# A change to a kernel

A Trainium2 kernel in raw Bass. Each change is traced through the code before it is run; then its result is given, and at the end why.

## The inputs

From the reference program:

~~~python
kernel_name = 'mk_dlrm_tower_d1_rec_r8_f29b60'
~~~

The reference program's inputs, by name, type and shape:

~~~text
r_dense_features: float32 [2048, 128]
ids: int32 [2048, 26]
tbl_0: float32 [1000, 128]
tbl_1: float32 [125000, 128]
tbl_2: float32 [12500, 128]
tbl_3: float32 [1250, 128]
tbl_4: float32 [12500, 128]
tbl_5: float32 [1000, 128]
tbl_6: float32 [1250, 128]
tbl_7: float32 [1000, 128]
tbl_8: float32 [1000, 128]
tbl_9: float32 [1000, 128]
tbl_10: float32 [12500, 128]
tbl_11: float32 [1000, 128]
tbl_12: float32 [1250, 128]
tbl_13: float32 [1250, 128]
tbl_14: float32 [1250, 128]
tbl_15: float32 [1000, 128]
tbl_16: float32 [1000, 128]
tbl_17: float32 [12500, 128]
tbl_18: float32 [1250, 128]
tbl_19: float32 [1250, 128]
tbl_20: float32 [1000, 128]
tbl_21: float32 [1000, 128]
tbl_22: float32 [1250, 128]
tbl_23: float32 [1000, 128]
tbl_24: float32 [1250, 128]
tbl_25: float32 [12500, 128]
W_top1: float32 [607, 512]
b_top1: float32 [512]
W_top2: float32 [512, 256]
b_top2: float32 [256]
W_top3: float32 [256, 1]
~~~

## The kernel

This version passes the check below.

~~~python
from contextlib import ExitStack
import numpy as np
import concourse.bass as bass
from concourse import mybir
F32 = mybir.dt.float32
I32 = mybir.dt.int32
ALU = mybir.AluOpType
ACT = mybir.ActivationFunctionType
P = 128
TABLES = 26
N = TABLES + 1
B = 2048
TILE_COUNT = B // P
GROUP = 256
GROUPS = B // GROUP
TILES = GROUP // P
SLOTS = 2 * TILES
HALF = N // 2
UNITS = HALF + 1
CHUNKS = -(-UNITS // 4)
H1, H2 = 512, 256
H1_CHUNKS, H2_CHUNKS = H1 // P, H2 // P
BLOCK = 4
BLOCK_COLS = BLOCK * N
TILE_BLOCKS = P // BLOCK
GROUP_BLOCKS = GROUP // BLOCK
BANK_BLOCKS = 512 // BLOCK_COLS
ROUND_BLOCKS = 2 * BANK_BLOCKS
TILE_ROUNDS = TILE_BLOCKS // ROUND_BLOCKS
ROUNDS = TILES * TILE_ROUNDS
PER_BANK = 4
TILE_BANKS = -(-N // PER_BANK)
TRANSPOSE_USES = TILES * TILE_BANKS
MLP_USES = H1_CHUNKS + H2_CHUNKS + 1
WIDE = 32
def dlrm_tower(nc, dense, ids, tables, w1_dense, w1_again, w1_units, b1, w2, b2, w3, identity, late_rows, y):
    ctx = ExitStack()
    with ctx:
        def sb(name, shape, dtype):
            return ctx.enter_context(nc.sbuf_tensor(name, shape, dtype))
        def ps(name, shape):
            return ctx.enter_context(nc.psum_tensor(name, shape, F32))
        def sem(name):
            return ctx.enter_context(nc.semaphore(name))
        identity_sb = sb("identity_sb", [P, P], F32)
        late_sb = sb("late_sb", [P, HALF], I32)
        w1d_sb = sb("w1d_sb", [P, H1], F32)
        w1a_sb = sb("w1a_sb", [P, H1], F32)
        w1u_sb = sb("w1u_sb", [P, CHUNKS, H1], F32)
        w2_sb = sb("w2_sb", [P, H1_CHUNKS, H2], F32)
        w3_sb = sb("w3_sb", [P, H2_CHUNKS], F32)
        b1_sb = sb("b1_sb", [P, H1_CHUNKS], F32)
        b2_sb = sb("b2_sb", [P, H2_CHUNKS], F32)
        ids_sb = sb("ids_sb", [P, SLOTS, TABLES], I32)
        rows = sb("rows", [P, SLOTS, N, P], F32)
        embed_t = sb("embed_t", [P, SLOTS, P, WIDE], F32)
        units = sb("units", [P, UNITS, GROUP_BLOCKS], F32)
        packed = sb("packed", [P, CHUNKS, BLOCK, GROUP_BLOCKS], F32)
        hidden1 = sb("hidden1", [P, H1_CHUNKS, GROUP], F32)
        hidden2 = sb("hidden2", [P, H2_CHUNKS, GROUP], F32)
        y_sb = sb("y_sb", [1, B], F32)
        transpose_ps = ps("transpose_ps", [P, 2, PER_BANK, P])
        gram_ps = ps("gram_ps", [P, 4, 512])
        mlp_ps = ps("mlp_ps", [P, 2, 512])
        weights_loaded = sem("weights_loaded")
        const_loaded = sem("const_loaded")
        ids_loaded = [sem(f"ids_loaded{i}") for i in range(SLOTS)]
        gathered = [sem(f"gathered{i}") for i in range(SLOTS)]
        dense_loaded = [sem(f"dense_loaded{i}") for i in range(SLOTS)]
        padding_zeroed = sem("padding_zeroed")
        w1_summed = sem("w1_summed")
        gathers_begun = sem("gathers_begun")
        rounds_begun = sem("rounds_begun")
        transposed = sem("transposed")
        embed_even = sem("embed_even")
        embed_odd = sem("embed_odd")
        gram_ready = sem("gram_ready")
        late_copied = sem("late_copied")
        early_copied = sem("early_copied")
        units_packed = sem("units_packed")
        mlp_ready = sem("mlp_ready")
        mlp_copied = sem("mlp_copied")
        y_stored = sem("y_stored")
        PACK_DMAS = 16
        GATHERS = 16 * TABLES
        def features(u):
            return range(PER_BANK * u, min(N, PER_BANK * (u + 1)))
        def gram_slot(i):
            b = 2 * (i % 2)
            return gram_ps[:, b:b + 2, 0:BANK_BLOCKS * BLOCK_COLS].rearrange("p a (q s m) -> p a q s m", s=BLOCK, m=N)
        def unit_slot(s, r, first, last):
            at = units[32 * s:32 * s + 32, first:last, r * ROUND_BLOCKS:(r + 1) * ROUND_BLOCKS]
            return at.rearrange("p k (a q) -> p a q k", a=2)
        block = ctx.enter_context(nc.Block())
        @block.sync
        def _(sp):
            def load_tile(i, slot, first):
                t = SLOTS * i + slot
                if not first:
                    sp.wait_ge(gathered[slot], GATHERS * i)
                    sp.wait_ge(transposed, TILE_BANKS * (SLOTS * (i - 1) + slot + 1))
                sp.dma_start(ids_sb[:, slot, :], ids[bass.ds(t * P, P), :]).then_inc(ids_loaded[slot], 16)
                sp.dma_start(rows[:, slot, 0, :], dense[bass.ds(t * P, P), :]).then_inc(dense_loaded[slot], 16)
            def pack(g):
                sp.wait_ge(early_copied, ROUNDS * (g + 1))
                for s in range(BLOCK):
                    for j in range(4):
                        some = len(range(j, UNITS, 4))
                        sp.dma_start(packed[32 * j:32 * j + 32, 0:some, s, :],
                                     units[32 * s:32 * s + 32, j:UNITS:4, :]).then_inc(units_packed, 16)
            for slot in range(SLOTS):
                load_tile(0, slot, True)
            sp.dma_start(identity_sb[:, :], identity).then_inc(const_loaded, 16)
            sp.dma_start(late_sb[:, :], late_rows).then_inc(const_loaded, 16)
            sp.dma_start(w1d_sb[:, :], w1_dense).then_inc(weights_loaded, 16)
            sp.dma_start(w1a_sb[:, :], w1_again).then_inc(weights_loaded, 16)
            sp.dma_start(w1u_sb[:, 0:CHUNKS - 1, :],
                         w1_units[0:(CHUNKS - 1) * P, :].rearrange("(c p) h -> p c h", p=P)).then_inc(weights_loaded, 16)
            sp.dma_start(w1u_sb[0:64, CHUNKS - 1, :], w1_units[(CHUNKS - 1) * P:, :]).then_inc(weights_loaded, 16)
            sp.dma_start(b1_sb[:, :], b1).then_inc(weights_loaded, 16)
            sp.dma_start(w2_sb[:, :, :], w2.rearrange("(c p) h -> p c h", p=P)).then_inc(weights_loaded, 16)
            sp.dma_start(b2_sb[:, :], b2).then_inc(weights_loaded, 16)
            sp.dma_start(w3_sb[:, :], w3).then_inc(weights_loaded, 16)
            with sp.Fori(0, GROUPS // 2 - 1) as i:
                for half in range(2):
                    for slot in range(half * TILES, (half + 1) * TILES):
                        load_tile(i + 1, slot, False)
                    pack(2 * i + half)
            pack(GROUPS - 2)
            pack(GROUPS - 1)
            sp.wait_ge(mlp_copied, MLP_USES * GROUPS + 1)
            sp.dma_start(y.rearrange("(a b) c -> a (b c)", a=1), y_sb[0:1, :]).then_inc(y_stored, 16)
            sp.wait_ge(y_stored, 16)
        @block.gpsimd
        def _(pool):
            def gather(i, slot):
                pool.wait_ge(ids_loaded[slot], 16 * (i + 1))
                pool.sem_inc(gathers_begun, 1)
                for f in range(TABLES):
                    nc.gpsimd.indirect_dma_start(
                        rows[:, slot, 1 + f, :], None, tables[f],
                        bass.IndirectOffsetOnAxis(ids_sb[:, slot, f:f + 1], 0)).then_inc(gathered[slot], 16)
            with pool.Fori(0, TILE_COUNT // SLOTS) as i:
                for slot in range(SLOTS):
                    gather(i, slot)
        def copy_transposes(copy, t2, u, buf):
            f = features(u)
            bank = (t2 * TILE_BANKS + u) % 2
            out = embed_t[:, buf * TILES + t2, :, f[0]:f[-1] + 1].rearrange("p b n -> p n b")
            return copy(out, transpose_ps[:, bank, 0:len(f), :])
        @block.scalar
        def _(act):
            def embed_copies(g, buf):
                for v in range(TRANSPOSE_USES // 2):
                    use = 2 * v
                    act.wait_ge(transposed, TRANSPOSE_USES * g + use + 1)
                    copy_transposes(nc.scalar.copy, use // TILE_BANKS, use % TILE_BANKS, buf).then_inc(embed_even, 1)
            def mlp_copies(g):
                for m in range(MLP_USES):
                    act.wait_ge(mlp_ready, MLP_USES * g + m + 1)
                    src = mlp_ps[:, m % 2, 0:GROUP]
                    if m < H1_CHUNKS:
                        nc.scalar.activation(hidden1[:, m, :], src, ACT.Relu, bias=b1_sb[:, m:m + 1]).then_inc(mlp_copied, 1)
                    elif m < H1_CHUNKS + H2_CHUNKS:
                        c = m - H1_CHUNKS
                        nc.scalar.activation(hidden2[:, c, :], src, ACT.Relu, bias=b2_sb[:, c:c + 1]).then_inc(mlp_copied, 1)
                    else:
                        out = y_sb[0:1, bass.ds(g * GROUP, GROUP)].rearrange("p (q s) -> p s q", s=BLOCK)
                        nc.scalar.copy(out, src[0:1, :].rearrange("p (s q) -> p s q", s=BLOCK)).then_inc(mlp_copied, 1)
            def late_columns(g):
                for r in range(ROUNDS):
                    act.wait_ge(gram_ready, ROUNDS * g + r + 1)
                    for s in range(BLOCK):
                        last = nc.scalar.copy(unit_slot(s, r, 0, UNITS),
                                              gram_slot(r)[32 * s:32 * s + 32, :, :, s, HALF:N])
                    last.then_inc(late_copied, 1)
            act.sem_inc(mlp_copied, 1)
            act.wait_ge(weights_loaded, 16 * 8)
            embed_copies(0, 0)
            late_columns(0)
            with act.Fori(0, GROUPS // 2 - 1) as i:
                for half in range(2):
                    g = 2 * i + 1 + half
                    embed_copies(g, 1 - half)
                    mlp_copies(g - 1)
                    late_columns(g)
            embed_copies(GROUPS - 1, 1)
            mlp_copies(GROUPS - 2)
            late_columns(GROUPS - 1)
            mlp_copies(GROUPS - 1)
        @block.vector
        def _(dve):
            def embed_copies(g, buf):
                for v in range(TRANSPOSE_USES // 2):
                    use = 2 * v + 1
                    dve.wait_ge(transposed, TRANSPOSE_USES * g + use + 1)
                    copy_transposes(nc.vector.tensor_copy, use // TILE_BANKS, use % TILE_BANKS, buf).then_inc(embed_odd, 1)
            def early_columns(g):
                for r in range(ROUNDS):
                    dve.wait_ge(late_copied, ROUNDS * g + r + 1)
                    dve.sem_inc(rounds_begun, 1)
                    for s in range(BLOCK):
                        rows_taken = late_sb[32 * s:32 * s + 32, None, None, :].to_broadcast([32, 2, BANK_BLOCKS, HALF])
                        last = nc.vector.copy_predicated(unit_slot(s, r, 1, UNITS), rows_taken,
                                                         gram_slot(r)[32 * s:32 * s + 32, :, :, s, 0:HALF])
                    last.then_inc(early_copied, 1)
            dve.wait_ge(const_loaded, 32)
            for slot in range(SLOTS):
                last = nc.vector.memset(embed_t[:, slot, :, N:WIDE], 0.0)
            last.then_inc(padding_zeroed, 1)
            embed_copies(0, 0)
            dve.wait_ge(weights_loaded, 16 * 8)
            nc.vector.tensor_tensor(w1d_sb[:, :], w1d_sb[:, :], w1a_sb[:, :], ALU.add).then_inc(w1_summed, 1)
            early_columns(0)
            with dve.Fori(0, GROUPS // 2 - 1) as i:
                for half in range(2):
                    g = 2 * i + 1 + half
                    embed_copies(g, 1 - half)
                    early_columns(g)
            embed_copies(GROUPS - 1, 1)
            early_columns(GROUPS - 1)
        @block.tensor
        def _(pe):
            def transposes(pair, buf, first):
                g = 2 * pair + buf
                for t2 in range(TILES):
                    slot = buf * TILES + t2
                    pe.wait_ge(dense_loaded[slot], 16 * (pair + 1))
                    pe.wait_ge(gathered[slot], GATHERS * (pair + 1))
                    for u in range(TILE_BANKS):
                        use = t2 * TILE_BANKS + u
                        if not (first and use < 2):
                            pe.wait_ge((embed_even, embed_odd)[use % 2], TRANSPOSE_USES // 2 * g + use // 2)
                        for i, f in enumerate(features(u)):
                            last = nc.tensor.transpose(transpose_ps[:, use % 2, i, :], rows[:, slot, f, :], identity_sb[:, :])
                        last.then_inc(transposed, 1)
            def grams(g, buf, first):
                for r in range(ROUNDS):
                    if r % TILE_ROUNDS == 0:
                        done = (r // TILE_ROUNDS + 1) * TILE_BANKS
                        pe.wait_ge(embed_even, TRANSPOSE_USES // 2 * g + (done + 1) // 2)
                        pe.wait_ge(embed_odd, TRANSPOSE_USES // 2 * g + done // 2)
                    if not (first and r < 2):
                        pe.wait_ge(early_copied, ROUNDS * g + r - 1)
                    slot = buf * TILES + r // TILE_ROUNDS
                    for i in range(ROUND_BLOCKS):
                        b = (r % TILE_ROUNDS) * ROUND_BLOCKS + i
                        at = (i % BANK_BLOCKS) * BLOCK_COLS
                        last = nc.tensor.matmul(gram_ps[:, 2 * (r % 2) + i // BANK_BLOCKS, at:at + BLOCK_COLS],
                                                embed_t[:, slot, b * BLOCK:(b + 1) * BLOCK, :],
                                                embed_t[:, slot, b * BLOCK:(b + 1) * BLOCK, 0:N],
                                                start=True, stop=True)
                    last.then_inc(gram_ready, 1)
            def dense_columns(buf):
                whole = embed_t[:, buf * TILES:(buf + 1) * TILES, :, 0]
                return whole.rearrange("p t (q s) -> p s t q", s=BLOCK)
            def mlp(g, buf):
                pe.wait_ge(units_packed, 16 * PACK_DMAS * (g + 1))
                for m in range(MLP_USES):
                    out = mlp_ps[:, m % 2, 0:GROUP]
                    need = {H1_CHUNKS: H1_CHUNKS, H1_CHUNKS + H2_CHUNKS: H1_CHUNKS + H2_CHUNKS}.get(m, max(m - 1, 0))
                    pe.wait_ge(mlp_copied, MLP_USES * g + need + 1)
                    if m < H1_CHUNKS:
                        h = slice(m * P, (m + 1) * P)
                        for c in range(CHUNKS):
                            k = P if c < CHUNKS - 1 else 64
                            nc.tensor.matmul(out, w1u_sb[0:k, c, h], packed[0:k, c, :, :], start=(c == 0), stop=False)
                        last = nc.tensor.matmul(out, w1d_sb[:, h], dense_columns(buf), start=False, stop=True)
                    elif m < H1_CHUNKS + H2_CHUNKS:
                        h = slice((m - H1_CHUNKS) * P, (m - H1_CHUNKS + 1) * P)
                        for c in range(H1_CHUNKS):
                            last = nc.tensor.matmul(out, w2_sb[:, c, h], hidden1[:, c, :], start=(c == 0), stop=(c == H1_CHUNKS - 1))
                    else:
                        for c in range(H2_CHUNKS):
                            last = nc.tensor.matmul(out[0:1, :], w3_sb[:, c:c + 1], hidden2[:, c, :],
                                                    start=(c == 0), stop=(c == H2_CHUNKS - 1))
                    last.then_inc(mlp_ready, 1)
            pe.wait_ge(const_loaded, 32)
            transposes(0, 0, True)
            pe.wait_ge(padding_zeroed, 1)
            grams(0, 0, True)
            pe.wait_ge(w1_summed, 1)
            pe.wait_ge(weights_loaded, 16 * 8)
            with pe.Fori(0, GROUPS // 2 - 1) as i:
                for half in range(2):
                    g, buf = 2 * i + 1 + half, 1 - half
                    transposes(i + half, buf, False)
                    mlp(g - 1, 1 - buf)
                    grams(g, buf, False)
            transposes(GROUPS // 2 - 1, 1, False)
            mlp(GROUPS - 2, 0)
            grams(GROUPS - 1, 1, False)
            mlp(GROUPS - 1, 1)
def unit_rows():
    def pair(i, j):
        i, j = min(i, j), max(i, j)
        return P + i * N - i * (i + 1) // 2 + (j - i - 1)
    seen, rows = set(), -np.ones((UNITS, 32), int)
    for k in range(UNITS):
        for n in range(N):
            m = k - 1 if k and k <= n < k + HALF else HALF + k
            if n != m and pair(n, m) not in seen:
                seen.add(pair(n, m))
                rows[k, n] = pair(n, m)
    assert len(seen) == N * (N - 1) // 2
    return rows.reshape(-1)
def by_partition(x):
    return np.ascontiguousarray(x.reshape(-1, P).T)
def kernel(**inputs):
    import concourse.bacc as bacc
    from concourse.bass_utils import run_bass_kernel_spmd
    a = {name: np.asarray(x) for name, x in inputs.items()}
    pairs = P + N * (N - 1) // 2
    w1 = a["W_top1"]
    where = unit_rows()
    w1_units = np.zeros((UNITS * 32, H1), w1.dtype)
    w1_units[where >= 0] = w1[where[where >= 0]]
    late = np.zeros((BLOCK, 32, HALF), np.int32)
    for k in range(1, UNITS):
        late[:, k:k + HALF, k - 1] = 1
    given = {
        "dense": a["r_dense_features"], "ids": a["ids"],
        **{f"table{f}": a[f"tbl_{f}"] for f in range(TABLES)},
        "w1_dense": np.ascontiguousarray(w1[0:P]), "w1_again": np.ascontiguousarray(w1[pairs:]), "w1_units": w1_units,
        "b1": by_partition(a["b_top1"]), "w2": a["W_top2"], "b2": by_partition(a["b_top2"]), "w3": by_partition(a["W_top3"]),
        "identity": np.eye(P, dtype=np.float32), "late_rows": late.reshape(P, HALF),
    }
    nc = bacc.Bacc("TRN2", target_bir_lowering=False, num_devices=1)
    aps = {n: nc.dram_tensor(n, x.shape, mybir.dt.from_np(x.dtype), kind="ExternalInput").ap() for n, x in given.items()}
    y = nc.dram_tensor("y", (B, 1), F32, kind="ExternalOutput").ap()
    tables = [aps.pop(f"table{f}") for f in range(TABLES)]
    dlrm_tower(nc, tables=tables, y=y, **aps)
    result = run_bass_kernel_spmd(nc, [given], core_ids=[0])
    return result.results[0]["y"]
~~~

## The check

Each version is built for the chip and then run in the instruction-level simulator with its race detector on. The run must end, and the outputs must be finite and agree with the reference within bounds. A version can fail by a data race, a semaphore race, a deadlock, NaN or inf, wrong values, a read of memory that it has not written, or a refusal by the build. The simulator fills memory that was never written with NaN and refuses most reads of bytes that still belong to an earlier tile.

## Change 1, to the kernel above

~~~diff
--- before.py
+++ after.py
@@ -3,6 +3,7 @@
 import concourse.bass as bass
 from concourse import mybir
 F32 = mybir.dt.float32
+F32R = mybir.dt.float32r
 I32 = mybir.dt.int32
 ALU = mybir.AluOpType
 ACT = mybir.ActivationFunctionType
@@ -10,6 +11,17 @@
 TABLES = 26
 N = TABLES + 1
 B = 2048
+HOT_ROWS = 1000
+HOT = 7
+ROWS = [1000, 125000, 12500, 1250, 12500, 1000, 1250, 1000, 1000, 1000, 12500, 1000, 1250, 1250, 1250, 1000, 1000,
+        12500, 1250, 1250, 1000, 1000, 1250, 1000, 1250, 12500]
+HOT_TABLES = [f for f in range(TABLES) if ROWS[f] == HOT_ROWS][:HOT]
+GATHERED_TABLES = [f for f in range(TABLES) if f not in HOT_TABLES]
+GATHERED = len(GATHERED_TABLES)
+FEATURES = [0] + [1 + f for f in GATHERED_TABLES + HOT_TABLES]
+HOT_FEATURE = 1 + GATHERED
+HOT_P = 125
+HOT_STEPS = HOT_ROWS // HOT_P
 TILE_COUNT = B // P
 GROUP = 256
 GROUPS = B // GROUP
@@ -25,15 +37,16 @@
 TILE_BLOCKS = P // BLOCK
 GROUP_BLOCKS = GROUP // BLOCK
 BANK_BLOCKS = 512 // BLOCK_COLS
-ROUND_BLOCKS = 2 * BANK_BLOCKS
+ROUND_BLOCKS = BANK_BLOCKS
 TILE_ROUNDS = TILE_BLOCKS // ROUND_BLOCKS
 ROUNDS = TILES * TILE_ROUNDS
 PER_BANK = 4
-TILE_BANKS = -(-N // PER_BANK)
+TILE_BANKS = -(-HOT_FEATURE // PER_BANK)
 TRANSPOSE_USES = TILES * TILE_BANKS
+HOT_AFTER = [[7 - 2 * i for i in reversed(range(HOT // 2))], [7 - 2 * i for i in reversed(range(HOT - HOT // 2))]]
 MLP_USES = H1_CHUNKS + H2_CHUNKS + 1
 WIDE = 32
-def dlrm_tower(nc, dense, ids, tables, w1_dense, w1_again, w1_units, b1, w2, b2, w3, identity, late_rows, y):
+def dlrm_tower(nc, dense, ids, hot_ids, row_numbers, tables, w1_dense, w1_again, w1_units, b1, w2, b2, w3, identity, late_rows, y):
     ctx = ExitStack()
     with ctx:
         def sb(name, shape, dtype):
@@ -52,21 +65,41 @@
         b1_sb = sb("b1_sb", [P, H1_CHUNKS], F32)
         b2_sb = sb("b2_sb", [P, H2_CHUNKS], F32)
         ids_sb = sb("ids_sb", [P, SLOTS, TABLES], I32)
-        rows = sb("rows", [P, SLOTS, N, P], F32)
+        rows = sb("rows", [P, TILES, HOT_FEATURE, P], F32)
+        hot_ids_sb = sb("hot_ids_sb", [P, B], F32R)
+        selector = sb("selector", [P, HOT, HOT_P], F32R)
+        row_numbers_sb = sb("row_numbers_sb", [HOT_P, HOT_STEPS], F32)
+        table_hi = sb("table_hi", [HOT_P, HOT, HOT_STEPS, P], F32R)
+        table_lo = sb("table_lo", [HOT_P, HOT, HOT_STEPS, P], F32R)
+        one_hot = sb("one_hot", [HOT_P, 2, HOT_STEPS, GROUP], F32R)
         embed_t = sb("embed_t", [P, SLOTS, P, WIDE], F32)
         units = sb("units", [P, UNITS, GROUP_BLOCKS], F32)
         packed = sb("packed", [P, CHUNKS, BLOCK, GROUP_BLOCKS], F32)
         hidden1 = sb("hidden1", [P, H1_CHUNKS, GROUP], F32)
         hidden2 = sb("hidden2", [P, H2_CHUNKS, GROUP], F32)
         y_sb = sb("y_sb", [1, B], F32)
+        raw_tables = [packed[0:HOT_P].rearrange("p c s q -> p (c s q)").rearrange("p (j d) -> p j d", d=P),
+                      hidden1[0:HOT_P].rearrange("p c b -> p (c b)").rearrange("p (j d) -> p j d", d=P)]
         transpose_ps = ps("transpose_ps", [P, 2, PER_BANK, P])
-        gram_ps = ps("gram_ps", [P, 4, 512])
+        gram_ps = ps("gram_ps", [P, 2, 512])
+        hot_ids_ps = ps("hot_ids_ps", [P, 512])
+        hot_ps = ps("hot_ps", [P, 512])
         mlp_ps = ps("mlp_ps", [P, 2, 512])
         weights_loaded = sem("weights_loaded")
         const_loaded = sem("const_loaded")
         ids_loaded = [sem(f"ids_loaded{i}") for i in range(SLOTS)]
-        gathered = [sem(f"gathered{i}") for i in range(SLOTS)]
-        dense_loaded = [sem(f"dense_loaded{i}") for i in range(SLOTS)]
+        gathered = [[sem(f"gathered{i}_{u}") for u in range(TILE_BANKS)] for i in range(TILES)]
+        dense_loaded = [sem(f"dense_loaded{i}") for i in range(TILES)]
+        raw_loaded = [sem(f"raw_loaded{i}") for i in range(2)]
+        hi_split = sem("hi_split")
+        lo_split = sem("lo_split")
+        hot_ids_zeroed = sem("hot_ids_zeroed")
+        hot_ids_loaded = sem("hot_ids_loaded")
+        selector_ready = sem("selector_ready")
+        hot_ids_ready = sem("hot_ids_ready")
+        one_hot_ready = sem("one_hot_ready")
+        hot_ready = sem("hot_ready")
+        hot_copied = sem("hot_copied")
         padding_zeroed = sem("padding_zeroed")
         w1_summed = sem("w1_summed")
         gathers_begun = sem("gathers_begun")
@@ -82,25 +115,27 @@
         mlp_copied = sem("mlp_copied")
         y_stored = sem("y_stored")
         PACK_DMAS = 16
-        GATHERS = 16 * TABLES
         def features(u):
-            return range(PER_BANK * u, min(N, PER_BANK * (u + 1)))
+            return range(PER_BANK * u, min(HOT_FEATURE, PER_BANK * (u + 1)))
+        def gathers(u):
+            return [f for f in features(u) if f > 0]
         def gram_slot(i):
-            b = 2 * (i % 2)
-            return gram_ps[:, b:b + 2, 0:BANK_BLOCKS * BLOCK_COLS].rearrange("p a (q s m) -> p a q s m", s=BLOCK, m=N)
+            return gram_ps[:, i % 2, 0:BANK_BLOCKS * BLOCK_COLS].rearrange("p (q s m) -> p q s m", s=BLOCK, m=N)
         def unit_slot(s, r, first, last):
             at = units[32 * s:32 * s + 32, first:last, r * ROUND_BLOCKS:(r + 1) * ROUND_BLOCKS]
-            return at.rearrange("p k (a q) -> p a q k", a=2)
+            return at.rearrange("p k q -> p q k")
         block = ctx.enter_context(nc.Block())
         @block.sync
         def _(sp):
-            def load_tile(i, slot, first):
-                t = SLOTS * i + slot
-                if not first:
-                    sp.wait_ge(gathered[slot], GATHERS * i)
-                    sp.wait_ge(transposed, TILE_BANKS * (SLOTS * (i - 1) + slot + 1))
+            def load_ids(t, slot):
                 sp.dma_start(ids_sb[:, slot, :], ids[bass.ds(t * P, P), :]).then_inc(ids_loaded[slot], 16)
-                sp.dma_start(rows[:, slot, 0, :], dense[bass.ds(t * P, P), :]).then_inc(dense_loaded[slot], 16)
+            def load_dense(t, t2):
+                sp.dma_start(rows[:, t2, 0, :], dense[bass.ds(t * P, P), :]).then_inc(dense_loaded[t2], 16)
+            def load_hot_table(k):
+                if k >= 2:
+                    sp.wait_ge(lo_split, k - 1)
+                sp.dma_start(raw_tables[k % 2], tables[HOT_TABLES[k]].rearrange("(p j) d -> p j d", p=HOT_P)).then_inc(
+                    raw_loaded[k % 2], 16)
             def pack(g):
                 sp.wait_ge(early_copied, ROUNDS * (g + 1))
                 for s in range(BLOCK):
@@ -108,10 +143,18 @@
                         some = len(range(j, UNITS, 4))
                         sp.dma_start(packed[32 * j:32 * j + 32, 0:some, s, :],
                                      units[32 * s:32 * s + 32, j:UNITS:4, :]).then_inc(units_packed, 16)
-            for slot in range(SLOTS):
-                load_tile(0, slot, True)
+            load_ids(0, 0)
             sp.dma_start(identity_sb[:, :], identity).then_inc(const_loaded, 16)
+            sp.dma_start(row_numbers_sb[:, :], row_numbers).then_inc(const_loaded, 16)
+            load_hot_table(0)
+            load_hot_table(1)
+            for slot in range(1, SLOTS):
+                load_ids(slot, slot)
+            for t2 in range(TILES):
+                load_dense(t2, t2)
             sp.dma_start(late_sb[:, :], late_rows).then_inc(const_loaded, 16)
+            for k in range(2, HOT):
+                load_hot_table(k)
             sp.dma_start(w1d_sb[:, :], w1_dense).then_inc(weights_loaded, 16)
             sp.dma_start(w1a_sb[:, :], w1_again).then_inc(weights_loaded, 16)
             sp.dma_start(w1u_sb[:, 0:CHUNKS - 1, :],
@@ -123,9 +166,15 @@
             sp.dma_start(w3_sb[:, :], w3).then_inc(weights_loaded, 16)
             with sp.Fori(0, GROUPS // 2 - 1) as i:
                 for half in range(2):
-                    for slot in range(half * TILES, (half + 1) * TILES):
-                        load_tile(i + 1, slot, False)
-                    pack(2 * i + half)
+                    g = 2 * i + half
+                    for t2 in range(TILES):
+                        sp.wait_ge(transposed, TRANSPOSE_USES * g + TILE_BANKS * (t2 + 1))
+                        load_dense(TILES * (g + 1) + t2, t2)
+                        load_ids(TILES * (g + 2) + t2, half * TILES + t2)
+                    pack(g)
+            for t2 in range(TILES):
+                sp.wait_ge(transposed, TRANSPOSE_USES * (GROUPS - 2) + TILE_BANKS * (t2 + 1))
+                load_dense(TILES * (GROUPS - 1) + t2, t2)
             pack(GROUPS - 2)
             pack(GROUPS - 1)
             sp.wait_ge(mlp_copied, MLP_USES * GROUPS + 1)
@@ -133,16 +182,26 @@
             sp.wait_ge(y_stored, 16)
         @block.gpsimd
         def _(pool):
-            def gather(i, slot):
+            def gather(i, slot, first):
+                t2 = slot % TILES
                 pool.wait_ge(ids_loaded[slot], 16 * (i + 1))
-                pool.sem_inc(gathers_begun, 1)
-                for f in range(TABLES):
-                    nc.gpsimd.indirect_dma_start(
-                        rows[:, slot, 1 + f, :], None, tables[f],
-                        bass.IndirectOffsetOnAxis(ids_sb[:, slot, f:f + 1], 0)).then_inc(gathered[slot], 16)
-            with pool.Fori(0, TILE_COUNT // SLOTS) as i:
+                for u in range(TILE_BANKS):
+                    if not first:
+                        pool.wait_ge(transposed, TILE_BANKS * (SLOTS * i + slot - TILES) + u + 1)
+                        pool.sem_inc(gathers_begun, 1)
+                    for f in gathers(u):
+                        table = GATHERED_TABLES[f - 1]
+                        nc.gpsimd.indirect_dma_start(
+                            rows[:, t2, f, :], None, tables[table],
+                            bass.IndirectOffsetOnAxis(ids_sb[:, slot, table:table + 1], 0)).then_inc(gathered[t2][u], 16)
+            gather(0, 0, True)
+            pool.wait_ge(hot_ids_zeroed, 1)
+            nc.gpsimd.dma_start(hot_ids_sb[0:HOT, :], hot_ids).then_inc(hot_ids_loaded, 16)
+            for slot in range(1, SLOTS):
+                gather(0, slot, slot < TILES)
+            with pool.Fori(1, TILE_COUNT // SLOTS) as i:
                 for slot in range(SLOTS):
-                    gather(i, slot)
+                    gather(i, slot, False)
         def copy_transposes(copy, t2, u, buf):
             f = features(u)
             bank = (t2 * TILE_BANKS + u) % 2
@@ -150,9 +209,10 @@
             return copy(out, transpose_ps[:, bank, 0:len(f), :])
         @block.scalar
         def _(act):
-            def embed_copies(g, buf):
-                for v in range(TRANSPOSE_USES // 2):
-                    use = 2 * v
+            def embed_copies(g, buf, t2):
+                for use in range(t2 * TILE_BANKS, (t2 + 1) * TILE_BANKS):
+                    if use % 2:
+                        continue
                     act.wait_ge(transposed, TRANSPOSE_USES * g + use + 1)
                     copy_transposes(nc.scalar.copy, use // TILE_BANKS, use % TILE_BANKS, buf).then_inc(embed_even, 1)
             def mlp_copies(g):
@@ -167,90 +227,142 @@
                     else:
                         out = y_sb[0:1, bass.ds(g * GROUP, GROUP)].rearrange("p (q s) -> p s q", s=BLOCK)
                         nc.scalar.copy(out, src[0:1, :].rearrange("p (s q) -> p s q", s=BLOCK)).then_inc(mlp_copied, 1)
-            def late_columns(g):
-                for r in range(ROUNDS):
-                    act.wait_ge(gram_ready, ROUNDS * g + r + 1)
-                    for s in range(BLOCK):
-                        last = nc.scalar.copy(unit_slot(s, r, 0, UNITS),
-                                              gram_slot(r)[32 * s:32 * s + 32, :, :, s, HALF:N])
-                    last.then_inc(late_copied, 1)
+            def late_columns(g, r):
+                act.wait_ge(gram_ready, ROUNDS * g + r + 1)
+                for s in range(BLOCK):
+                    last = nc.scalar.copy(unit_slot(s, r, 0, UNITS), gram_slot(r)[32 * s:32 * s + 32, :, s, HALF:N])
+                last.then_inc(late_copied, 1)
+            def hot_copy(g, k, buf):
+                act.wait_ge(hot_ready, HOT * g + k + 1)
+                out = embed_t[:, buf * TILES:(buf + 1) * TILES, :, HOT_FEATURE + k]
+                nc.scalar.copy(out, hot_ps[:, 0:GROUP].rearrange("p (t b) -> p t b", t=TILES)).then_inc(hot_copied, 1)
+            def group(g, buf, mlp_before, hot_next):
+                hot = iter(range(HOT))
+                for t2 in range(TILES):
+                    embed_copies(g, buf, t2)
+                    for r in range(TILE_ROUNDS):
+                        late_columns(g, t2 * TILE_ROUNDS + r)
+                        if hot_next and r in HOT_AFTER[t2]:
+                            hot_copy(g + 1, next(hot), 1 - buf)
+                    if mlp_before and t2 == 0:
+                        mlp_copies(g - 1)
             act.sem_inc(mlp_copied, 1)
+            for k in range(HOT):
+                act.wait_ge(raw_loaded[k % 2], 16 * (k // 2 + 1))
+                nc.scalar.copy(table_hi[:, k], raw_tables[k % 2]).then_inc(hi_split, 1)
+                hot_copy(0, k, 0)
+            group(0, 0, False, True)
             act.wait_ge(weights_loaded, 16 * 8)
-            embed_copies(0, 0)
-            late_columns(0)
             with act.Fori(0, GROUPS // 2 - 1) as i:
                 for half in range(2):
-                    g = 2 * i + 1 + half
-                    embed_copies(g, 1 - half)
-                    mlp_copies(g - 1)
-                    late_columns(g)
-            embed_copies(GROUPS - 1, 1)
-            mlp_copies(GROUPS - 2)
-            late_columns(GROUPS - 1)
+                    group(2 * i + 1 + half, 1 - half, True, True)
+            group(GROUPS - 1, 1, True, False)
             mlp_copies(GROUPS - 1)
         @block.vector
         def _(dve):
-            def embed_copies(g, buf):
-                for v in range(TRANSPOSE_USES // 2):
-                    use = 2 * v + 1
+            def embed_copies(g, buf, t2):
+                for use in range(t2 * TILE_BANKS, (t2 + 1) * TILE_BANKS):
+                    if use % 2 == 0:
+                        continue
                     dve.wait_ge(transposed, TRANSPOSE_USES * g + use + 1)
                     copy_transposes(nc.vector.tensor_copy, use // TILE_BANKS, use % TILE_BANKS, buf).then_inc(embed_odd, 1)
-            def early_columns(g):
-                for r in range(ROUNDS):
-                    dve.wait_ge(late_copied, ROUNDS * g + r + 1)
-                    dve.sem_inc(rounds_begun, 1)
-                    for s in range(BLOCK):
-                        rows_taken = late_sb[32 * s:32 * s + 32, None, None, :].to_broadcast([32, 2, BANK_BLOCKS, HALF])
-                        last = nc.vector.copy_predicated(unit_slot(s, r, 1, UNITS), rows_taken,
-                                                         gram_slot(r)[32 * s:32 * s + 32, :, :, s, 0:HALF])
-                    last.then_inc(early_copied, 1)
-            dve.wait_ge(const_loaded, 32)
+            def early_columns(g, r):
+                dve.wait_ge(late_copied, ROUNDS * g + r + 1)
+                dve.sem_inc(rounds_begun, 1)
+                for s in range(BLOCK):
+                    rows_taken = late_sb[32 * s:32 * s + 32, None, :].to_broadcast([32, BANK_BLOCKS, HALF])
+                    last = nc.vector.copy_predicated(unit_slot(s, r, 1, UNITS), rows_taken,
+                                                     gram_slot(r)[32 * s:32 * s + 32, :, s, 0:HALF])
+                last.then_inc(early_copied, 1)
+            def make_one_hot(g, k, buf, first):
+                i = HOT * g + k
+                if not first:
+                    dve.wait_ge(hot_ready, i - 1)
+                dve.wait_ge(hot_ids_ready, i + 1)
+                ids_over = hot_ids_ps[0:HOT_P, None, 0:GROUP].to_broadcast([HOT_P, HOT_STEPS, GROUP])
+                numbers_over = row_numbers_sb[:, :, None].to_broadcast([HOT_P, HOT_STEPS, GROUP])
+                nc.vector.tensor_tensor(one_hot[:, (HOT * buf + k) % 2], ids_over, numbers_over, ALU.is_equal).then_inc(
+                    one_hot_ready, 1)
+            def group(g, buf, hot_next):
+                hot = iter(range(1, HOT))
+                for t2 in range(TILES):
+                    embed_copies(g, buf, t2)
+                    if hot_next and t2 == 0:
+                        make_one_hot(g + 1, 0, 1 - buf, False)
+                    for r in range(TILE_ROUNDS):
+                        early_columns(g, t2 * TILE_ROUNDS + r)
+                        if hot_next and r in HOT_AFTER[t2]:
+                            for k in [k for k in [next(hot, HOT)] if k < HOT]:
+                                make_one_hot(g + 1, k, 1 - buf, False)
+            nc.vector.memset(hot_ids_sb[:, :].bitcast(F32), 0.0).then_inc(hot_ids_zeroed, 1)
+            dve.wait_ge(const_loaded, 16 * 3)
+            nc.vector.tensor_copy(selector[:, :, :], identity_sb[:, 0:HOT, None].to_broadcast([P, HOT, HOT_P])).then_inc(
+                selector_ready, 1)
             for slot in range(SLOTS):
                 last = nc.vector.memset(embed_t[:, slot, :, N:WIDE], 0.0)
             last.then_inc(padding_zeroed, 1)
-            embed_copies(0, 0)
+            make_one_hot(0, 0, 0, True)
+            for k in range(HOT):
+                dve.wait_ge(hi_split, k + 1)
+                nc.vector.tensor_tensor(table_lo[:, k], raw_tables[k % 2], table_hi[:, k].bitcast(F32),
+                                        ALU.subtract).then_inc(lo_split, 1)
+                if k + 1 < HOT:
+                    make_one_hot(0, k + 1, 0, k == 0)
+            group(0, 0, True)
             dve.wait_ge(weights_loaded, 16 * 8)
             nc.vector.tensor_tensor(w1d_sb[:, :], w1d_sb[:, :], w1a_sb[:, :], ALU.add).then_inc(w1_summed, 1)
-            early_columns(0)
             with dve.Fori(0, GROUPS // 2 - 1) as i:
-                for half in range(2):
-                    g = 2 * i + 1 + half
-                    embed_copies(g, 1 - half)
-                    early_columns(g)
-            embed_copies(GROUPS - 1, 1)
-            early_columns(GROUPS - 1)
+                group(2 * i + 1, 1, True)
+                group(2 * i + 2, 0, True)
+            group(GROUPS - 1, 1, False)
         @block.tensor
         def _(pe):
-            def transposes(pair, buf, first):
-                g = 2 * pair + buf
-                for t2 in range(TILES):
-                    slot = buf * TILES + t2
-                    pe.wait_ge(dense_loaded[slot], 16 * (pair + 1))
-                    pe.wait_ge(gathered[slot], GATHERS * (pair + 1))
-                    for u in range(TILE_BANKS):
-                        use = t2 * TILE_BANKS + u
-                        if not (first and use < 2):
-                            pe.wait_ge((embed_even, embed_odd)[use % 2], TRANSPOSE_USES // 2 * g + use // 2)
-                        for i, f in enumerate(features(u)):
-                            last = nc.tensor.transpose(transpose_ps[:, use % 2, i, :], rows[:, slot, f, :], identity_sb[:, :])
-                        last.then_inc(transposed, 1)
-            def grams(g, buf, first):
-                for r in range(ROUNDS):
+            def transposes(g, t2, first):
+                pe.wait_ge(dense_loaded[t2], 16 * (g + 1))
+                for u in range(TILE_BANKS):
+                    use = t2 * TILE_BANKS + u
+                    pe.wait_ge(gathered[t2][u], 16 * len(gathers(u)) * (g + 1))
+                    if not (first and use < 2):
+                        pe.wait_ge((embed_even, embed_odd)[use % 2], TRANSPOSE_USES // 2 * g + use // 2)
+                    for i, f in enumerate(features(u)):
+                        last = nc.tensor.transpose(transpose_ps[:, use % 2, i, :], rows[:, t2, f, :], identity_sb[:, :])
+                    last.then_inc(transposed, 1)
+            def broadcast_ids(g, k):
+                nc.tensor.matmul(hot_ids_ps[0:HOT_P, 0:GROUP], selector[:, k, :], hot_ids_sb[:, bass.ds(g * GROUP, GROUP)],
+                                 start=True, stop=True).then_inc(hot_ids_ready, 1)
+            def look_up(g, k, buf, first=False):
+                i = HOT * g + k
+                pe.wait_ge(one_hot_ready, i + 1)
+                if k + 1 < HOT:
+                    broadcast_ids(g, k + 1)
+                if not first:
+                    pe.wait_ge(hot_copied, i)
+                parts = [(table, j) for j in range(HOT_STEPS) for table in (table_hi, table_lo)]
+                for table, j in parts:
+                    last = nc.tensor.matmul(hot_ps[:, 0:GROUP], table[:, k, j, :], one_hot[:, (HOT * buf + k) % 2, j, :],
+                                            start=(j == 0 and table is table_hi),
+                                            stop=(j == HOT_STEPS - 1 and table is table_lo))
+                last.then_inc(hot_ready, 1)
+            def grams(g, t2, buf, first, hot):
+                for r in range(t2 * TILE_ROUNDS, (t2 + 1) * TILE_ROUNDS):
                     if r % TILE_ROUNDS == 0:
-                        done = (r // TILE_ROUNDS + 1) * TILE_BANKS
+                        done = (t2 + 1) * TILE_BANKS
                         pe.wait_ge(embed_even, TRANSPOSE_USES // 2 * g + (done + 1) // 2)
                         pe.wait_ge(embed_odd, TRANSPOSE_USES // 2 * g + done // 2)
+                        pe.wait_ge(hot_copied, HOT * (g + 1))
                     if not (first and r < 2):
                         pe.wait_ge(early_copied, ROUNDS * g + r - 1)
-                    slot = buf * TILES + r // TILE_ROUNDS
+                    slot = buf * TILES + t2
                     for i in range(ROUND_BLOCKS):
                         b = (r % TILE_ROUNDS) * ROUND_BLOCKS + i
-                        at = (i % BANK_BLOCKS) * BLOCK_COLS
-                        last = nc.tensor.matmul(gram_ps[:, 2 * (r % 2) + i // BANK_BLOCKS, at:at + BLOCK_COLS],
+                        at = i * BLOCK_COLS
+                        last = nc.tensor.matmul(gram_ps[:, r % 2, at:at + BLOCK_COLS],
                                                 embed_t[:, slot, b * BLOCK:(b + 1) * BLOCK, :],
                                                 embed_t[:, slot, b * BLOCK:(b + 1) * BLOCK, 0:N],
                                                 start=True, stop=True)
                     last.then_inc(gram_ready, 1)
+                    if hot and r % TILE_ROUNDS in HOT_AFTER[t2]:
+                        look_up(g + 1, next(hot), 1 - buf)
             def dense_columns(buf):
                 whole = embed_t[:, buf * TILES:(buf + 1) * TILES, :, 0]
                 return whole.rearrange("p t (q s) -> p s t q", s=BLOCK)
@@ -275,21 +387,30 @@
                             last = nc.tensor.matmul(out[0:1, :], w3_sb[:, c:c + 1], hidden2[:, c, :],
                                                     start=(c == 0), stop=(c == H2_CHUNKS - 1))
                     last.then_inc(mlp_ready, 1)
-            pe.wait_ge(const_loaded, 32)
-            transposes(0, 0, True)
+            def group(g, buf, first, mlp_before, hot_next):
+                hot = iter(range(HOT)) if hot_next else None
+                for t2 in range(TILES):
+                    transposes(g, t2, first)
+                    if hot_next and t2 == 0:
+                        broadcast_ids(g + 1, 0)
+                    grams(g, t2, buf, first, hot)
+                    if mlp_before and t2 == 0:
+                        mlp(g - 1, 1 - buf)
+            pe.wait_ge(const_loaded, 16 * 3)
+            pe.wait_ge(selector_ready, 1)
+            pe.wait_ge(hot_ids_loaded, 16)
+            broadcast_ids(0, 0)
+            for k in range(HOT):
+                pe.wait_ge(lo_split, k + 1)
+                look_up(0, k, 0, first=(k == 0))
             pe.wait_ge(padding_zeroed, 1)
-            grams(0, 0, True)
+            group(0, 0, True, False, True)
             pe.wait_ge(w1_summed, 1)
             pe.wait_ge(weights_loaded, 16 * 8)
             with pe.Fori(0, GROUPS // 2 - 1) as i:
                 for half in range(2):
-                    g, buf = 2 * i + 1 + half, 1 - half
-                    transposes(i + half, buf, False)
-                    mlp(g - 1, 1 - buf)
-                    grams(g, buf, False)
-            transposes(GROUPS // 2 - 1, 1, False)
-            mlp(GROUPS - 2, 0)
-            grams(GROUPS - 1, 1, False)
+                    group(2 * i + 1 + half, 1 - half, False, True, True)
+            group(GROUPS - 1, 1, False, True, False)
             mlp(GROUPS - 1, 1)
 def unit_rows():
     def pair(i, j):
@@ -299,9 +420,10 @@
     for k in range(UNITS):
         for n in range(N):
             m = k - 1 if k and k <= n < k + HALF else HALF + k
-            if n != m and pair(n, m) not in seen:
-                seen.add(pair(n, m))
-                rows[k, n] = pair(n, m)
+            row = pair(FEATURES[n], FEATURES[m]) if n != m else -1
+            if row not in seen | {-1}:
+                seen.add(row)
+                rows[k, n] = row
     assert len(seen) == N * (N - 1) // 2
     return rows.reshape(-1)
 def by_partition(x):
@@ -319,7 +441,8 @@
     for k in range(1, UNITS):
         late[:, k:k + HALF, k - 1] = 1
     given = {
-        "dense": a["r_dense_features"], "ids": a["ids"],
+        "dense": a["r_dense_features"], "ids": a["ids"], "hot_ids": np.ascontiguousarray(a["ids"].T[HOT_TABLES]),
+        "row_numbers": np.arange(HOT_ROWS, dtype=np.float32).reshape(HOT_P, HOT_STEPS),
         **{f"table{f}": a[f"tbl_{f}"] for f in range(TABLES)},
         "w1_dense": np.ascontiguousarray(w1[0:P]), "w1_again": np.ascontiguousarray(w1[pairs:]), "w1_units": w1_units,
         "b1": by_partition(a["b_top1"]), "w2": a["W_top2"], "b2": by_partition(a["b_top2"]), "w3": by_partition(a["W_top3"]),
~~~

### Trace

1. Hunks in the diff's order.
- Constants: seven 1000-row tables become "hot", HOT_FEATURE = 20, ROUND_BLOCKS 8 to 4, TILE_BANKS 5, TRANSPOSE_USES 10, ROUNDS = 16.
- Buffers: `rows` shrinks to two slots of 20 features. New are `hot_ids_sb`, `selector`, `row_numbers_sb`, `table_hi`, `table_lo`, `one_hot`, and the `raw_tables` aliases over `packed` and `hidden1`. PSUM: `gram_ps` 2 banks, plus `hot_ids_ps` and `hot_ps`.
- Semaphores: `gathered[t2][u]`, `dense_loaded[t2]`, and the hot ones.
- `gram_slot`, `unit_slot`: one bank per round.
- Sync: loads per tile, hot tables, `load_dense` before `pack(g)`.
- Pool: gathers wait per bank on `transposed`; one casting DMA.
- Scalar, vector, tensor: work per tile; hot look-ups interleaved; `mlp(g - 1)` moves to after the first tile's grams.
- Host: `FEATURES` permutes the pairs; two new inputs.

2. Space. PSUM: 2+2+1+1+2 = 8 banks, which fits. SBUF bytes per partition: identity 512, late 52, w1d and w1a 4096, w1u 8192, w2 4096, w3/b1/b2 32, ids 416, rows 20480, hot_ids 8192, selector 3500, row_numbers 32, hi and lo 57344, one_hot 16384, embed_t 65536, units 3584, packed 4096, hidden1 4096, hidden2 2048, y 8192. Total 210880. The Trainium skill's SBUF page gives about 208 KiB usable, so about 2,000 B remain; rounding of the few small tensors costs about a hundred. It fits narrowly.

3. Operand legality. The int32 to float32r load is `nc.gpsimd.dma_start(hot_ids_sb[0:HOT, :], hot_ids)`; the Trainium skill's DMA page allows a cast only from GpSimd, which is the issuer here. `make_one_hot` has one PSUM input (`hot_ids_ps`) and one SBUF input. The float32r matmul operands are written as float32r by a copy, subtract, compare or DMA, except the zero fill through `.bitcast(F32)`. The skill does not state a builder rule on that fill, so a small doubt stays.

4. Look-up values. `selector[p,k,c]` equals `identity[p,k]`, so the broadcast gives `hot_ids[k,b]` on 125 partitions. Table row p*8+j sits at (p, j), and `row_numbers` reshaped (125, 8) agrees. `table_hi` plus `table_lo` restores the fp32 value. Partitions 7 to 127 of `hot_ids_sb` are zero by the memset, ordered by `hot_ids_zeroed` and `hot_ids_loaded`. `FEATURES` is applied in `unit_rows`, matching `GATHERED_TABLES + HOT_TABLES`. Values close.

5. Raw tables. Does load k overwrite a buffer still read? `sp.wait_ge(lo_split, k - 1)` means split k-2 is done, which followed `hi_split`. `raw_loaded` reaches 16, 32, 48, 64 with one load in flight per semaphore. Later users of `packed` and `hidden1` follow PE's `pe.wait_ge(lo_split, k + 1)`. Closed.

6. Hot pipeline. `HOT_AFTER` is [3,5,7] and [1,3,5,7], seven slots. For look-up i, the one-hot buffer is i % 2 because `buf` has the parity of g; `dve.wait_ge(hot_ready, i - 1)` covers look-up i-2. `hot_ids_ps` is rewritten only after `one_hot_ready` i+1. `hot_ps` is rewritten after `hot_copied` i. At i=0 and 1 nothing is pending; at i=7, `broadcast_ids(1, 0)` follows `look_up(0, 6)`, which waited for one-hot 7. Does DVE stall on PE in a ring? One-hot k is made at slot k-1, PE broadcasts k in look-up k-1, and gram r needs only early r-1. No ring.

7. Gathers and tile loads. Tile T waits `transposed` ≥ 5(T-2)+u+1; T=2 waits 1 to 5, T=15 waits up to 70. PE waited `gathered` of that bank before those transposes. `ids_sb` slot half*2+t2 is reloaded with tile 2(g+2)+t2 after tile 2g+t2 was transposed, hence after its gathers landed. The last g in the loop is 5, loading ids tiles 14 and 15; the tail loads dense for group 7. Transpose banks: use u waits `5g + use//2`, right for both parities. Closed.

8. Moved `mlp`. In the earlier code PE ran `transposes(g)`, `mlp(g - 1)`, `grams(g)`, and `mlp` begins with `pe.wait_ge(units_packed, 16 * PACK_DMAS * (g + 1))`. So `gram_ready` of g implied that the pack of g-1 had finished reading `units`. The new `group` runs `transposes(g, t2, first)`, then `grams(g, t2, buf, first, hot)`, and only then `if mlp_before and t2 == 0: mlp(g - 1, 1 - buf)`. Is `units` protected some other way?

`units` is still one buffer, `[P, UNITS, GROUP_BLOCKS]`. At g=1, `pack(0)` waits `early_copied` ≥ 16 and issues 16 DMAs reading `units[32 * s:32 * s + 32, j:UNITS:4, :]`, all 64 blocks. ACT's `late_columns(1, 0)` waits only `gram_ready` ≥ 17 and writes `unit_slot(s, 0, 0, UNITS)`, blocks 0 to 3, every unit: bytes that `pack(0)` reads.

9. Search for an ordering path into `gram_ready` 17. PE's `transposes(1, 0)` waits `dense_loaded[0]` ≥ 32, but SP issues that load before `pack(0)`; it also waits gathers, which depend on `transposed`. `grams(1, 0)` waits `embed_even`, `embed_odd`, `hot_copied` ≥ 14 and, at r=0, `early_copied` ≥ 15. No `units_packed`, whose only wait is in `mlp`. ACT's own `mlp_copies(g - 1)` comes after all eight `late_columns` of the first tile. DVE's `early_columns(1, 0)` waits `late_copied` only, so it races as well. A middle group, g=4, is the same: the latest pack known done on PE is that of g=2, from `mlp(2)` in group 3. At g=7, eight rounds of writes over blocks 0 to 31 again precede `mlp(6)`.

The second tile's rounds are safe, since they follow `mlp(g-1)`. By the full-count rule in the skill's DMA page the semaphore's full count shows that the reads ended; that SP has issued `pack(0)` does not.

10. Other moved accesses. `packed`: `pack(g)` follows round 16(g+1), after `mlp(g-1)`. `embed_t` hot columns 20 to 26 of the other buffer are written after its grams; `mlp(g-1)` reads column 0 only. Both hold.

11. Forecast: the unordered write of `units` by `late_columns(1, 0..7)` against the reads by `pack(0)` exists on every schedule and should be reported as a data race. Wrong values could follow too, but the detector meets the race first. A build refusal over the float32r operands is the lesser possibility.

Verdict before the run: it fails with a data race (chance of passing: 4 in 100).

### Result

The version failed with a data race.

~~~text
RaceCondition: Single-core race (core 0)
WRITE(units) without proper synchronization with prior op READ(units) that updates units_packed to 16, but this WRITE only waited on units_packed >= 0. The prior op is SDMA packets on HWDGE queue of SP (qSPDynamicHW) engines 0,1,2,3,4,5,6,7,8,9,10,11,12,13,14,15 (#28 on engine 0).
Prior Instruction I-139 :  SP DMACopy wait:S[early_copied]>=R[SP_tmp_136] out=[dt.float32@packed_set:[[1024, 32], [256, 4], [1, 64]]] in=[dt.float32@units_set:[[896, 32], [256, 4], [1, 64]]] queue=qSPDynamicHW mode=Copy oob_is_err=True cce_op=AluOpType.bypass single_packet=False ant_dge_precooked=False  update:S[units_packed]+=16
Current Instruction I-1014 : ACT TensorCopy wait:S[gram_ready]>=R[Activation_tmp_1011] out=[dt.float32@units_set:[[896, 32], [1, 4], [64, 14]]] in=[dt.float32@gram_ps_set+13:[[1024, 32], [108, 4], [1, 14]]] 
~~~

## Trying a fix

Steps 8 and 9 found it: I-139 is a `pack` DMA reading `units` (`units_packed` +16), and I-1014 is the `late_columns` copy waiting only on `gram_ready`. The writer must wait for all packs of earlier groups; ACT can do so while `mlp` stays moved.

~~~diff
--- before.py
+++ after.py
@@ -241,4 +241,6 @@
                 for t2 in range(TILES):
                     embed_copies(g, buf, t2)
+                    if mlp_before and t2 == 0:
+                        act.wait_ge(units_packed, 16 * PACK_DMAS * g)
                     for r in range(TILE_ROUNDS):
                         late_columns(g, t2 * TILE_ROUNDS + r)
~~~

ACT at group g waits for 256 * g, the full count through `pack(g - 1)`; DVE follows through `late_copied`. That pack needs only `early_copied` at 16 * g and earlier transposes, so no ring forms. `pack(g)` increments only after the group's writes, hence after the wait, so no semaphore race arises. `mlp_before` holds exactly for g from 1 to 7. The main risk is a hidden second fault in the hot path. Chance of passing: 87 in 100.

The patched version passed the check.

The run confirms that the added wait on `units_packed` ends the race without a deadlock; no chip ran it. It cures the fault, giving up overlap between `pack(g - 1)` and the first tile's late columns; grams from r=2 inherit the wait. "The writer must wait" is too strict: PE could take the same wait before it signals `gram_ready`, and ACT would inherit it. A second copy of `units` would be another way, but its 3584 bytes per partition exceed the about 2,000 that step 2 leaves. "needs only" omits SP's earlier `lo_split` waits, up to 5.

## Why change 1 failed

A buffer that a DMA reads may be overwritten by a compute engine only once the DMA's reads are known to have ended, as by a wait for that DMA's full completion count, made by the writer or by an engine whose later signal reaches the writer, directly or through other engines. Before the change PE gave this: `mlp(g - 1)` stood before `grams(g)`, so `gram_ready` carried it. The rule comes from the code and the race report. The Trainium skill's DMA page states that only the full count shows a transfer has finished, so a chip could pack the next group's data (not run).

The trace in hindsight. Steps 8 and 9 decided it. One false step: 6, "gram r needs only early r-1". At r=0 and r=8 `grams` also waits `embed_even`, `embed_odd` and `hot_copied` ≥ HOT * (g + 1), as step 9 lists for r=0; the absence of a ring is borne out by the patched version. The SBUF sum of 210880 bytes recounts correctly. The build got through to simulation, which settles steps 2 and 3: the space fits and the `.bitcast(F32)` zero fill was accepted.

To carry over. When a consumer that holds the only wait on a DMA's completion is moved later in an engine's order, check which earlier writes to the DMA's source buffer relied on that wait through another engine's semaphore.
